# Expert gate moved to a native Silu activation with gates computed in pairs, and part of the scan's C-multiply moved to the Vector engine

A Trainium2 kernel in raw Bass, reviewed for correctness before it was run.

## The reference

~~~python
import numpy as np
import jax
import jax.numpy as jnp
def _softmax(x, axis=-1):
    return jax.nn.softmax(x, axis=axis)
def _gelu(x):
    return jax.nn.gelu(x, approximate=True)
def _silu(x):
    return jax.nn.silu(x)
def _sigmoid(x):
    return jax.nn.sigmoid(x)
def _layernorm(x, axis=-1, eps=1e-05):
    m = jnp.mean(x, axis=axis, keepdims=True)
    v = jnp.var(x, axis=axis, keepdims=True)
    return (x - m) / jnp.sqrt(v + eps)
def _scatter_add(tgt, idx, src, axis=0):
    return tgt.at[idx].add(src)
def _segment_sum(src, seg, n):
    return jax.ops.segment_sum(src, seg, n)
kernel_name = 'mk_prb_d1_jaxref_r4_7eaeff'
def setup_inputs(seed: int=0):
    np.random.seed(seed)
    _w = jnp.asarray
    def _L0_attn_setup():
        import jax, jax.numpy as jnp
        import numpy as np
        EPS = 1e-12
        def _l2norm(t, axis=-1):
            return t / jnp.maximum(jnp.linalg.norm(t, axis=axis, keepdims=True), EPS)
        def _selective_scan(u, delta, A, Bm, Cm, D):
            uT = u.transpose(2, 0, 1)
            dT = delta.transpose(2, 0, 1)
            BT = Bm.transpose(2, 0, 1)
            CT = Cm.transpose(2, 0, 1)
            h0 = jnp.zeros(u.shape[:2] + (A.shape[1],), u.dtype)
            def step(h, inp):
                u_t, d_t, b_t, c_t = inp
                dA = jnp.exp(d_t[..., None] * A)
                h = dA * h + (d_t * u_t)[..., None] * b_t[:, None, :]
                y = jnp.einsum('bdn,bn->bd', h, c_t)
                return (h, y)
            _, ys = jax.lax.scan(step, h0, (uT, dT, BT, CT))
            y = ys.transpose(1, 2, 0)
            return y + D[None, :, None] * u
        key = jax.random.key(seed)
        ks = jax.random.split(key, 8)
        B, N, d_inner, d_state, dt_rank, K = (8, 512, 256, 16, 32, 8)
        x = jax.random.normal(ks[0], (B, N, d_inner), jnp.float32)
        means = jax.random.normal(ks[1], (K, d_inner), jnp.float32)
        prompt_weight = jax.random.normal(ks[2], (d_state, d_inner), jnp.float32) * d_inner ** (-0.5)
        x_proj_weight = jax.random.normal(ks[3], (dt_rank + 2 * d_state, d_inner), jnp.float32) * d_inner ** (-0.5)
        dt_init_std = dt_rank ** (-0.5)
        dt_projs_weight = jax.random.uniform(ks[4], (d_inner, dt_rank), jnp.float32, -dt_init_std, dt_init_std)
        dt = jnp.exp(jax.random.uniform(ks[5], (d_inner,), jnp.float32) * (np.log(0.1) - np.log(0.001)) + np.log(0.001))
        dt = jnp.clip(dt, 0.0001, None)
        dt_projs_bias = dt + jnp.log(-jnp.expm1(-dt))
        A_logs = jnp.log(jnp.broadcast_to(jnp.arange(1, d_state + 1, dtype=jnp.float32), (d_inner, d_state)))
        Ds = jnp.ones((d_inner,), jnp.float32)
        return {'x': x, 'means': means, 'prompt_weight': prompt_weight, 'x_proj_weight': x_proj_weight, 'dt_projs_weight': dt_projs_weight, 'dt_projs_bias': dt_projs_bias, 'A_logs': A_logs, 'Ds': Ds}
    _L0_attn_in = _L0_attn_setup()
    def _L0_ffn_setup():
        import jax, jax.numpy as jnp
        import numpy as np
        B, S, D = (4, 512, 256)
        E, H, TOP_K = (8, 512, 2)
        key = jax.random.key(seed)
        k_x, k_g, k_w1, k_w2, k_w3 = jax.random.split(key, 5)
        s_d = 1.0 / np.sqrt(D)
        s_h = 1.0 / np.sqrt(H)
        return {'x': jax.random.normal(k_x, (B, S, D), dtype=jnp.float32), 'w_gate': jax.random.normal(k_g, (D, E), dtype=jnp.float32) * s_d, 'w1': jax.random.normal(k_w1, (E, D, H), dtype=jnp.float32) * s_d, 'w3': jax.random.normal(k_w3, (E, D, H), dtype=jnp.float32) * s_d, 'w2': jax.random.normal(k_w2, (E, H, D), dtype=jnp.float32) * s_h}
    _L0_ffn_in = _L0_ffn_setup()
    _d = {'L0_attn_x': _L0_attn_in['x'], 'L0_attn_means': _L0_attn_in['means'], 'L0_attn_prompt_weight': _L0_attn_in['prompt_weight'], 'L0_attn_x_proj_weight': _L0_attn_in['x_proj_weight'], 'L0_attn_dt_projs_weight': _L0_attn_in['dt_projs_weight'], 'L0_attn_dt_projs_bias': _L0_attn_in['dt_projs_bias'], 'L0_attn_A_logs': _L0_attn_in['A_logs'], 'L0_attn_Ds': _L0_attn_in['Ds'], 'L0_ffn_w_gate': _L0_ffn_in['w_gate'], 'L0_ffn_w1': _L0_ffn_in['w1'], 'L0_ffn_w3': _L0_ffn_in['w3'], 'L0_ffn_w2': _L0_ffn_in['w2']}
    _x0 = _d['L0_attn_x']
    _d['L0_attn_x'] = jax.random.normal(jax.random.fold_in(jax.random.key(seed), 1), (2, 2048, 256), dtype=_x0.dtype)
    del _x0
    return _d
def reference(L0_attn_x, L0_attn_means, L0_attn_prompt_weight, L0_attn_x_proj_weight, L0_attn_dt_projs_weight, L0_attn_dt_projs_bias, L0_attn_A_logs, L0_attn_Ds, L0_ffn_w_gate, L0_ffn_w1, L0_ffn_w3, L0_ffn_w2):
    def _L0_attn_ref(x, means, prompt_weight, x_proj_weight, dt_projs_weight, dt_projs_bias, A_logs, Ds):
        import jax, jax.numpy as jnp
        import numpy as np
        EPS = 1e-12
        def _l2norm(t, axis=-1):
            return t / jnp.maximum(jnp.linalg.norm(t, axis=axis, keepdims=True), EPS)
        def _selective_scan(u, delta, A, Bm, Cm, D):
            uT = u.transpose(2, 0, 1)
            dT = delta.transpose(2, 0, 1)
            BT = Bm.transpose(2, 0, 1)
            CT = Cm.transpose(2, 0, 1)
            h0 = jnp.zeros(u.shape[:2] + (A.shape[1],), u.dtype)
            def step(h, inp):
                u_t, d_t, b_t, c_t = inp
                dA = jnp.exp(d_t[..., None] * A)
                h = dA * h + (d_t * u_t)[..., None] * b_t[:, None, :]
                y = jnp.einsum('bdn,bn->bd', h, c_t)
                return (h, y)
            _, ys = jax.lax.scan(step, h0, (uT, dT, BT, CT))
            y = ys.transpose(1, 2, 0)
            return y + D[None, :, None] * u
        dt_rank = dt_projs_weight.shape[1]
        d_state = A_logs.shape[1]
        scores = jnp.einsum('bnd,kd->bnk', _l2norm(x), _l2norm(means))
        buckets = jnp.argmax(jax.lax.stop_gradient(scores), axis=-1)
        sort_idx = jnp.argsort(buckets, axis=-1, stable=True)
        inv_idx = jnp.argsort(sort_idx, axis=-1)
        xs = jnp.take_along_axis(x, sort_idx[..., None], axis=1)
        b_sorted = jnp.take_along_axis(buckets, sort_idx, axis=1)
        cluster_prompts = means @ prompt_weight.T
        prompt = cluster_prompts[b_sorted]
        u = xs.transpose(0, 2, 1)
        x_dbl = jnp.einsum('bdl,cd->bcl', u, x_proj_weight)
        dts = x_dbl[:, :dt_rank]
        Bm = x_dbl[:, dt_rank:dt_rank + d_state]
        Cm = x_dbl[:, dt_rank + d_state:] + prompt.transpose(0, 2, 1)
        delta = jax.nn.softplus(jnp.einsum('brl,dr->bdl', dts, dt_projs_weight) + dt_projs_bias[None, :, None])
        A = -jnp.exp(A_logs)
        y = _selective_scan(u, delta, A, Bm, Cm, Ds)
        y = y.transpose(0, 2, 1)
        out = jnp.take_along_axis(y, inv_idx[..., None], axis=1)
        return out
    def _L0_ffn_ref(x, w_gate, w1, w3, w2):
        import jax, jax.numpy as jnp
        import numpy as np
        B, S, D = (4, 512, 256)
        E, H, TOP_K = (8, 512, 2)
        bsz, seq_len, embed_dim = x.shape
        xt = x.reshape(-1, embed_dim)
        T = xt.shape[0]
        logits = xt @ w_gate
        top_logits, sel = jax.lax.top_k(logits, TOP_K)
        probs = jax.nn.softmax(top_logits, axis=-1).astype(x.dtype)
        h = jax.nn.silu(jnp.einsum('td,edh->eth', xt, w1)) * jnp.einsum('td,edh->eth', xt, w3)
        y = jnp.einsum('eth,ehd->etd', h, w2)
        t_idx = jnp.arange(T)
        yk = y[sel.T, t_idx[None, :], :]
        out = jnp.einsum('ktd,tk->td', yk, probs)
        return out.reshape(bsz, seq_len, embed_dim)
    x = L0_attn_x
    xn = _layernorm(x, axis=-1)
    x = x + _L0_attn_ref(xn, L0_attn_means, L0_attn_prompt_weight, L0_attn_x_proj_weight, L0_attn_dt_projs_weight, L0_attn_dt_projs_bias, L0_attn_A_logs, L0_attn_Ds) + _L0_ffn_ref(xn, L0_ffn_w_gate, L0_ffn_w1, L0_ffn_w3, L0_ffn_w2)
    return x
_drawn_inputs = setup_inputs
def setup_inputs(seed=0):
    import zlib
    import numpy as np
    out = dict(_drawn_inputs(seed))
    spreads = {'L0_attn_Ds': (1.0, 0.2)}
    factors = {}
    for name, (base, spread) in spreads.items():
        noise = np.random.default_rng([zlib.crc32(name.encode()), seed]).standard_normal(out[name].shape)
        drawn = base * np.exp(spread * noise) if base else spread * noise
        out[name] = jnp.asarray(drawn.astype(out[name].dtype))
    for name, factor in factors.items():
        out[name] = (out[name] * factor).astype(out[name].dtype)
    return out
~~~

## The kernel before

This version passed the check below.

Parts that the change does not touch are left out, as marked.

~~~python
from contextlib import ExitStack
import concourse.bass as bass
from concourse import mybir
F32 = mybir.dt.float32
U32 = mybir.dt.uint32
I32 = mybir.dt.int32
ALU = mybir.AluOpType
ACT = mybir.ActivationFunctionType
AX = mybir.AxisListType.X
P = 128
BATCH, LEN, D = 2, 2048, 256
TOK = BATCH * LEN
NT = TOK // P
KC = D // P
NB = 8
NS, DTR = 16, 32
NX = DTR + 2 * NS
E, H = 8, 512
HC = H // P
ROWW = D + 1
FT = (2 * TOK) // P + E - 1
FTP = FT + 1
CH = 512
NCH = TOK // CH
CPB = LEN // CH
TPC = CH // P
DG = 32
G = D // DG
NH = 4
RING = 4
UNITS = NCH * G
REST = UNITS + 1
SCAN_UNITS = {3: (0, 1), 6: (2, 3)}
XR, XT, YE = 6, 4, 3
CONST_LOADS, CONST2_LOADS = 5, 8
GRP = 8
NGRP = 2 * NT // GRP
HOT = 3
EARLY = 3
EPS_LN, EPS_NORM = 1e-5, 1e-12
BIG = 3.0e38
def program(nc, x_in, means_in, prompt_in, xproj_in, dtw_in, dtb_in, alog_in, ds_in, gate_in, w1_in, w3_in, w2_in, out):
    with ExitStack() as ctx:
        def sb(name, shape, dt=F32):
            return ctx.enter_context(nc.sbuf_tensor(name, shape, dt))
        def sem(name):
            return ctx.enter_context(nc.semaphore(name))
        def dram(name, shape):
            return nc.dram_tensor(name, shape, F32, kind="Internal").ap()
        xs_d = dram("xs_d", [TOK, D + 1])
        xn_d = dram("xn_d", [TOK + P, D])
        bc_d = dram("bc_d", [NCH, 2 * NS, CH])
        dd_d = dram("dd_d", [NCH * D, 2 * CH])
        ring = sb("ring", [P, RING, NH, CH])
        bc = sb("bc", [P, 2, 2, NH, CH])
        late = sb("late", [P, 2 * 2 * CH + 2 * TPC * D])
# ... lines 57 to 175 left out
        def ps(name, cols):
            return ctx.enter_context(nc.psum_tensor(name, [P, cols], F32))
        pb = ps("pb", 1024)
        fa = [ps("fa0", 512), ps("fa1", 512)]
        fb = [ps("fb0", 512), ps("fb1", 512)]
        pd = fb[1]
        pt = ps("pt", 512)
        py = ps("py", 512)
        pz = py
        rows_ps = [(fa[0][:, :], fb[0][:, :]), (pb[:, 0:512], pb[:, 512:1024])]
        x_ps = [fa[1][:, 0:CH // 2], fa[1][:, CH // 2:CH]]
        inv = py[:, 0:2 * FTP].rearrange("p (a j) -> p a j", a=2)
        delta_ps = [fb[1], pt]
        names = """passed x_in0 x_in1 const_in const2_in pad_ready xn_put w1_in w3_in w2_in ln_stats ln_var ln_sd ln_rows0 ln_rows1
        ln_tr ln_ev ln_mm ln_lgt ln_back skip_ready acc_put pool_const dve_const small_tr small_cp cp_ready norm_sq
        norm_sqrt norm_ready sqrt_v sqrt_done chain masks_ready ranks_ready gap_ready exp_gap probs_ready pos_ready
        ffn_pos_ready pool_step xs_put0 xs_put1 oh_a_done oh_e_done oh_b_done oh_p_done inv_step etab_ready tab_ready aneg_exp xs_in0 xs_in1 pr_tr pr_ut pr_os pr_x
        pr_xd pr_dp0 pr_dp1 pr_dh0 pr_dh1 pr_ab pr_ex pr_ln pr_de pr_du bc_put0 bc_put1 dd_put00 dd_put01 dd_put10
        dd_put11 pr_ids pr_re bc_in dd_in0 dd_in1 exp_done du_put dbu_done scan_done h_ready hc_done sum_done state_cleared y1_done
        ytr_done ya_done hc_last xr_in0 xr_in1 xr_in2 xr_in3 xr_in4 xr_in5 xtr_done xt_done a_done b_done tanh_done s1_done silu_done
        htr_done ht_done w2_done ye_done added""".split()
        S = {n: sem(n) for n in names}
        x_sem = [S["x_in0"], S["x_in1"]]
        dd_in = [S["dd_in0"], S["dd_in1"]]
        xr_in = [S[f"xr_in{k}"] for k in range(XR)]
        block = ctx.enter_context(nc.Block())
        def apart(eng):
            eng.sem_inc(S["passed"], 1)
        def x_turned(j):
            return py if j == 0 else pt if j <= REST else pb
        def experts_by(u):
            return max(0, u)
        LAST_SCANS = UNITS
        def scans_by(u):
            c, g = u // G, u % G
            return 0 if c == 0 else (c - 1) * TPC + sum(len(SCAN_UNITS[k]) for k in SCAN_UNITS if k <= g)
        def unit_of_expert(j):
            return min(j + 1, UNITS - 1)
        def landed_expert(j):
            return 16 * (1 + j + 1 + scans_by(unit_of_expert(j)) + (TPC if j > LAST_SCANS else 0))
        def landed_scan(c, n):
            u = (c + 1) * G + next(k for k in SCAN_UNITS if n in SCAN_UNITS[k])
            return 16 * (1 + experts_by(u - 1) + c * TPC + n + 1)
        @block.sync
        def _(sp):
# ... lines 221 to 223 left out
            with sp.Fori(1, NCH // 2) as i:
                for h in range(2):
                    sp.wait_ge(x_sem[h], 16 * i)
                    apart(sp)
                    sp.dma_start(xin[:, bass.ds(8 * i + 4 * h, TPC), :],
                                 x_v[bass.ds(2 * i + h, 1), :, :, :].rearrange("o p j d -> (o p) j d")).then_inc(x_sem[h], 16)
            def load_up(e, w, src):
                sp.dma_start(w[:, e * KC * H:(e + 1) * KC * H].rearrange("p (k h) -> p k h", k=KC),
                             src[e].rearrange("(k p) h -> p k h", p=P)).then_inc(S["w1_in" if w is w1 else "w3_in"], 16)
            acc_v = out[0:TOK, :].rearrange("(q j p) d -> q p j d", p=P, j=TPC)
            for q in range(NCH):
# ... lines 235 to 245 left out
            def load_sorted(c):
                sp.wait_ge(S[f"xs_put{c // CPB}"], 16 * NT // BATCH)
                if c >= 2:
                    sp.wait_ge(S["pr_tr"], c - 1)
                    sp.wait_ge(S["pr_ids"], c - 1)
                sp.dma_start(prep[c % 2]["xsr"], xs_v[c]).then_inc(S[f"xs_in{c % 2}"], 16)
            def store_dd(c):
# ... lines 253 to 261 left out
            def load_dd(u):
                if u >= 2:
                    sp.wait_ge(S["exp_done"], u - 1)
                    sp.wait_ge(S["du_put"], u - 1)
                for q in range(P // DG):
                    sp.dma_start(dd[DG * q:DG * q + DG, u % 2, :, :].rearrange("p k c -> p (k c)"),
                                 dd_d[u * DG:u * DG + DG, :]).then_inc(dd_in[u % 2], 16)
            def load_bc(c, q):
                for r in range(2):
                    n = r * NS + NH * q
                    src = bc_d[c:c + 1, n:n + NH, :].rearrange("o n c -> o (n c)").to_broadcast([DG, NH * CH])
                    sp.dma_start(bc[DG * q:DG * q + DG, c % 2, r, :, :], src).then_inc(S["bc_in"], 16)
            def load_down(e):
                sp.dma_start(w2[:, e * HC * D:(e + 1) * HC * D].rearrange("p (k d) -> p k d", k=HC),
# ... lines 276 to 313 left out
            for u in range(UNITS):
# ... lines 315 to 317 left out
                if u == 2:
                    for e in range(EARLY, E):
                        load_up(e, w3, w3_in)
                        load_down(e)
                if u == 3:
                    for n in range(KC * 2):
                        sp.wait_ge(S[f"dd_put{n // 2}{n % 2}"], 16 * NCH // 2)
                    for n in range(2):
                        sp.wait_ge(S[f"bc_put{n}"], 32 * NCH // 2)
                if g == 4 and c + 1 < NCH:
                    if c:
                        sp.wait_ge(S["hc_done"], G * c)
                    sp.wait_ge(S["bc_in"], 128 * (c + 1))
                if g >= 4 and c + 1 < NCH:
                    load_bc(c + 1, g - 4)
        @block.gpsimd
        def _(po):
            po.memset(ident[:, :], 0.0).then_inc(S["pool_step"], 1)
            po.memset(fold[:, :], 0.0).then_inc(S["pool_step"], 1)
            po.memset(tri, 1.0).then_inc(S["pool_step"], 1)
            po.wait_ge(S["pool_step"], 3)
            po.affine_select(out=ident[:, :], in_=ident[:, :], compare_op=ALU.not_equal, fill=1.0, base=0,
                             pattern=[[-1, P]], channel_multiplier=1).then_inc(S["pool_const"], 1)
            for q in range(P // DG):
                po.affine_select(out=fold[:, :], in_=fold[:, :], compare_op=ALU.not_equal, fill=1.0, base=-DG * q,
# ... lines 343 to 351 left out
            po.iota(jt, [[1, FTP]], base=0, channel_multiplier=0, allow_small_or_imprecise_dtypes=True).then_inc(S["pool_const"], 1)
            po.iota(c512, [[CH, NCH]], base=0, channel_multiplier=0, allow_small_or_imprecise_dtypes=True).then_inc(S["pool_const"], 1)
            po.iota(iota512[:, :], [[1, CH]], base=0, channel_multiplier=0, allow_small_or_imprecise_dtypes=True).then_inc(S["pool_const"], 1)
            def scatter(dst, index, t, done):
                po.indirect_dma_start(dst[:, :], bass.IndirectOffsetOnAxis(ap=index[:, t:t + 1], axis=0),
                                      row[:, t, 0:dst.shape[1]], None).then_inc(done, 16)
            for i in range(NCH // 2):
                po.wait_ge(S["ln_stats"], i + 1)
# ... lines 360 to 370 left out
            def gather(j):
                if j >= XR:
                    po.wait_ge(S["xtr_done"], j - XR + 1)
                po.indirect_dma_start(xr[j % XR], None, xn_d[:, :],
                                      bass.IndirectOffsetOnAxis(ap=tab.bitcast(U32)[:, j, 0:1], axis=0)).then_inc(xr_in[j % XR], 16)
            def add_expert(j):
                po.wait_ge(S["ye_done"], j + 2)
                po.wait_ge(S["added"], landed_expert(j) - 16)
                po.indirect_dma_start(out[:, :], bass.IndirectOffsetOnAxis(ap=tab.bitcast(U32)[:, j, 0:1], axis=0),
                                      ye[j % YE], None, compute_op=ALU.add).then_inc(S["added"], 16)
            def add_scan(c, n, after):
                po.wait_ge(S["ya_done"], G * (c + 1))
                po.wait_ge(S["added"], after)
                po.indirect_dma_start(out[:, :], bass.IndirectOffsetOnAxis(ap=ids[:, TPC * c + n:TPC * c + n + 1], axis=0),
                                      ya[c % 2][:, n, :], None, compute_op=ALU.add).then_inc(S["added"], 16)
            def multiply(u, states):
                r = ring[:, u % RING, states, :].rearrange("p n c -> p (n c)")
                return po.tensor_tensor(r, r, bc[:, u // G % 2, 1, states, :].rearrange("p n c -> p (n c)"), ALU.mult)
            po.wait_ge(S["xn_put"], 16 * (NCH + 1))
            po.wait_ge(S["pr_tr"], NCH - 1)
            po.wait_ge(S["pr_ids"], NCH - 1)
            po.wait_ge(S["tab_ready"], 1)
            gather(0)
            gather(1)
            for h in range(KC):
                po.wait_ge(S[f"dd_put0{h}"], 16 * NCH // 2)
            for j in range(2, XR):
                gather(j)
            po.wait_ge(S["acc_put"], 16 * NCH)
            for u in range(UNITS):
                c, g = u // G, u % G
                j = u - 1
                if j >= 0:
                    gather(j + XR)
                scans = SCAN_UNITS.get(g, ()) if c else ()
                split = 1 if scans else NH // 2
                po.wait_ge(S["h_ready"], u + 1)
                done = multiply(u, slice(0, split))
                for n in scans:
                    add_scan(c - 1, n, landed_scan(c - 1, scans[0]) - 16)
                if u < UNITS - 1:
                    done = multiply(u, slice(split, NH))
                elif split < NH // 2:
                    done = multiply(u, slice(split, NH // 2))
                done.then_inc(S["hc_done"], 1)
                if j >= 0:
                    add_expert(j)
            for j in range(UNITS - 1, FT):
                if j + XR < FT:
                    gather(j + XR)
                add_expert(j)
                if j == LAST_SCANS:
                    for n in range(TPC):
                        add_scan(NCH - 1, n, landed_expert(j))
            po.wait_ge(S["added"], landed_expert(FT - 1))
        @block.scalar
        def _(ac):
            for group, name in ((((mnat, means_in), (pnat, prompt_in), (xpnat, xproj_in),
                                  (dtnat, dtw_in.rearrange("(k p) r -> p k r", p=P)),
                                  (wg[:, :, NB:2 * NB], gate_in.rearrange("(k p) e -> p k e", p=P))), "const_in"),
                                ((*((dtb[:, k:k + 1], dtb_in[P * k:P * k + P].rearrange("(p o) -> p o", o=1))
                                    for k in range(KC)),
                                  *((dcol[:, k:k + 1], ds_in[P * k:P * k + P].rearrange("(p o) -> p o", o=1)) for k in range(KC)),
                                  *((aneg[DG * q:DG * q + DG, :].rearrange("p (g n) -> p g n", g=G),
                                     alog_in.rearrange("(g d) (q n) -> q d g n", d=DG, n=NH)[q])
                                    for q in range(P // DG))), "const2_in")):
                for dst, src in group:
                    ac.dma_start(dst, src).then_inc(S[name], 16)
            ac.wait_ge(S["const_in"], 16 * CONST_LOADS)
            ac.wait_ge(S["norm_sq"], 1)
# ... lines 441 to 465 left out
            ac.wait_ge(S["sqrt_v"], 1)
            ac.activation(rn, var, ACT.Sqrt, scale=float(D)).then_inc(S["sqrt_done"], 1)
            ac.preload_act_table_set("natural_log_exp_and_others")
            ac.wait_ge(S["gap_ready"], 1)
# ... lines 470 to 493 left out
            def softplus_exp(c):
                for h in range(KC):
                    e = prep[c % 2]["el"][h]
                    ac.wait_ge(S["pr_ab"], KC * c + h + 1)
                    ac.activation(e, e, ACT.Exp, scale=-1.0).then_inc(S["pr_ex"], 1)
            def softplus_ln(c):
                for h in range(KC):
# ... lines 501 to 503 left out
            def exps(u):
                ac.wait_ge(dd_in[u % 2], 64 * (u // 2 + 1))
                if u == 0:
                    ac.wait_ge(S["pr_tr"], NCH)
                    ac.wait_ge(S["pr_ids"], NCH)
                    ac.wait_ge(S["pr_du"], KC * (NCH - 2))
                elif u == 1:
# ... lines 511 to 513 left out
                elif u == 2:
                    ac.wait_ge(S["dd_put11"], 16 * NCH // 2)
                if u >= RING:
                    ac.wait_ge(S["sum_done"], u - RING + 1)
                g = u % G
                for n in range(NH):
                    ins = ac.activation(ring[:, u % RING, n, :], dd[:, u % 2, 0, :], ACT.Exp,
                                        scale=aneg[:, NH * g + n:NH * g + n + 1])
                ins.then_inc(S["exp_done"], 1)
            def put_du(u):
                if u:
                    ac.wait_ge(S["dbu_done"], 2 * u)
                else:
                    ac.wait_ge(dd_in[0], 64)
                    ac.wait_ge(S["pr_re"], KC * NCH)
                ac.copy(pd[:, :], dd[:, u % 2, 1, :]).then_inc(S["du_put"], 1)
            def take_y(u):
                c, g = u // G, u % G
                ac.wait_ge(S["ytr_done"], u + 1)
                if u + 1 < UNITS:
                    ac.wait_ge(S["sum_done"], u + 2)
                if g == 0 and c >= 2:
                    ac.wait_ge(S["added"], landed_scan(c - 2, TPC - 1))
                ac.copy(ya[c % 2][:, :, DG * g:DG * g + DG], pz[:, 384:512].rearrange("p (j d) -> p j d", j=TPC)).then_inc(S["ya_done"], 1)
            def take_sum(u):
                ac.wait_ge(S["sum_done"], u + 1)
                if u:
                    ac.wait_ge(S["ytr_done"], u)
                ac.copy(y1[:, :], pz[:, 256:384]).then_inc(S["y1_done"], 1)
            def evac_xt(j):
                ac.wait_ge(S["xtr_done"], j + 1)
                if j == 2:
                    ac.wait_ge(S["dd_put00"], 16 * NCH // 2)
                ac.copy(xt[j % XT], x_turned(j)[:, 0:D]).then_inc(S["xt_done"], 1)
            def weigh(g):
                ac.wait_ge(S["oh_b_done"], g + 1)
                for t in range(GRP):
                    at = GRP * g + t
                    ins = ac.activation(oh_b[g % HOT][:, t, 1, :], oh_b[g % HOT][:, t, 1, :], ACT.Copy,
                                        scale=prf[:, at // NT, at % NT:at % NT + 1])
                ins.then_inc(S["oh_p_done"], 1)
            for g in range(NGRP - 2):
# ... lines 556 to 559 left out
            for c in range(NCH):
                if c + 1 < NCH:
                    take_u(c + 1)
                softplus_abs(c)
                softplus_exp(c)
                if c + 1 < NCH:
                    take_x(c + 1)
                else:
                    evac_xt(0)
                softplus_ln(c)
                if c == 0:
                    weigh(NGRP - 1)
            ac.wait_ge(S["aneg_exp"], 2)
            def tanh(j):
                ac.wait_ge(S["a_done"], j + 1)
                ac.activation(sg[:, j % 2, :], fa[j % 2][:, :], ACT.Tanh, scale=0.5).then_inc(S["tanh_done"], 1)
            def evac_ht(j):
                ac.wait_ge(S["htr_done"], j + 1)
                if j == 0:
                    ac.wait_ge(S["bc_put0"], 32 * NCH // 2)
                ac.copy(ht, pt[:, :]).then_inc(S["ht_done"], 1)
            def evac_y(j):
                ac.wait_ge(S["w2_done"], j + 1)
                if j >= YE:
                    ac.wait_ge(S["added"], landed_expert(j - YE))
                elif j == 2:
                    ac.wait_ge(S["dd_put01"], 16 * NCH // 2)
                ac.activation(ye[j % YE], py[:, 0:D], ACT.Copy, scale=tab[:, j, 1:2]).then_inc(S["ye_done"], 1)
            ac.sem_inc(S["ye_done"], 1)
            put_du(0)
            exps(0)
            tanh(0)
            evac_xt(1)
            exps(1)
            for j in range(1, FT):
                u = j
                tanh(j)
                if u < UNITS:
                    put_du(u)
                evac_ht(j - 1)
                if 3 <= u < UNITS + 3:
                    take_y(u - 3)
                if 2 <= u < UNITS + 2:
                    take_sum(u - 2)
                if j + 1 < FT:
                    evac_xt(j + 1)
                if u + 1 < UNITS:
                    exps(u + 1)
                evac_y(j - 1)
            evac_ht(FT - 1)
            evac_y(FT - 1)
        @block.vector
        def _(ve):
            chained = [0]
            def link(ins, base=0):
                chained[0] += 1
                ins.then_inc(S["chain"], 1)
                ve.wait_ge(S["chain"], base + chained[0])
            ve.memset(wg[:, :, 2 * NB:DG], 0.0)
            ve.memset(pad, 0.0).then_inc(S["pad_ready"], 1)
            ve.memset(ones, 1.0)
            ve.memset(state[:, :], 0.0)
            link(ve.memset(cpT[:, :], 0.0))
            ve.engine_nop().then_inc(S["dve_const"], 1)
            ve.wait_ge(S["const_in"], 16 * CONST_LOADS)
            ve.tensor_tensor_reduce(mjunk, mnat, mnat, 1.0, 0.0, ALU.mult, ALU.add, msum).then_inc(S["norm_sq"], 1)
            ve.wait_ge(S["norm_sqrt"], 1)
            link(ve.tensor_scalar(mrec, mrec, EPS_NORM, None, ALU.max))
            link(ve.reciprocal(mrec, mrec))
            ve.tensor_scalar(mnrm, mnat, mrec, None, ALU.mult).then_inc(S["norm_ready"], 1)
            before_ln = chained[0]
            LN_LINKS = 7
            with ve.Fori(0, NCH // 2) as i:
# ... lines 633 to 644 left out
                ve.tensor_copy(mean[:, bass.ds(q8, 2 * TPC)], mv[:, :, 0])
                ve.tensor_scalar(rt, mv[:, :, 1], EPS_LN, None, ALU.add).then_inc(S["ln_var"], 1)
                ve.wait_ge(S["ln_var"], i + 1)
                ve.wait_ge(S["ln_sd"], i + 1)
# ... lines 649 to 652 left out
                link(ve.tensor_tensor(rs, rs, sd, ALU.mult), base)
                ve.tensor_copy(rstd[:, bass.ds(q8, 2 * TPC)], rs).then_inc(S["ln_stats"], 1)
                for t in range(TPC):
                    ve.tensor_scalar(row[:, bass.ds(q8 + t, 1), 0:D].rearrange("p o d -> p (o d)"),
# ... lines 657 to 664 left out
            for k in range(KC):
                ve.tensor_scalar(skip[:, P * k:P * k + P], ident[:, :], dcol[:, k:k + 1], None, ALU.mult).then_inc(S["skip_ready"], 1)
            ve.wait_ge(S["ln_rows1"], NT // 2)
            def over_k(v):
# ... lines 669 to 753 left out
            ve.wait_ge(S["aneg_exp"], 1)
            ve.tensor_scalar(aneg[:, :], aneg[:, :], -1.0, None, ALU.mult).then_inc(S["aneg_exp"], 1)
            def one_hots(g):
                at = GRP * g % NT
# ... lines 758 to 776 left out
            def take_ids(c):
                ve.wait_ge(S[f"xs_in{c % 2}"], 16 * (c // 2 + 1))
                ve.tensor_copy(ids[:, TPC * c:TPC * c + TPC], prep[c % 2]["xsr"].bitcast(U32)[:, :, D]).then_inc(S["pr_ids"], 1)
            def prepare(c):
                buf = prep[c % 2]
                if c + 1 < NCH:
                    take_ids(c + 1)
                for h in range(KC):
# ... lines 785 to 787 left out
                    ve.tensor_scalar(buf["dd"][h][:, 0, :], delta_ps[h][:, :], dtb[:, h:h + 1], 0.0, ALU.add,
                                     ALU.max).then_inc(S["pr_re"], 1)
                if c == 0:
                    expert_table()
                if c + 2 < NCH:
                    cluster_rows(c + 2)
                for h in range(KC):
                    n = KC * c + h
                    delta, du = buf["dd"][h][:, 0, :], buf["dd"][h][:, 1, :]
                    ve.wait_ge(S["pr_ln"], n + 1)
                    ve.wait_ge(S["pr_re"], n + 1)
                    ve.tensor_tensor(delta, delta, buf["el"][h], ALU.add).then_inc(S["pr_de"], 1)
                    ve.wait_ge(S["pr_de"], n + 1)
                    ve.wait_ge(S["pr_ut"], KC * (c + 1))
                    ve.tensor_tensor(du, delta, ut[c % 3][:, h, :], ALU.mult).then_inc(S["pr_du"], 1)
            def half_unit(u, half2):
                c, g = u // G, u % G
                if half2 == 0:
                    ve.wait_ge(S["du_put"], u + 1)
                    if g == 0:
                        ve.wait_ge(S["bc_in"], 128 * (c + 1))
                if u or half2:
                    ve.wait_ge(S["scan_done"], 4 * u + 2 * half2)
                ve.tensor_tensor(pb[:, :].rearrange("p (n c) -> p n c", n=2),
                                 pd[:, :].rearrange("p (o c) -> p o c", o=1).to_broadcast([P, 2, CH]),
                                 bc[:, c % 2, 0, 2 * half2:2 * half2 + 2, :], ALU.mult).then_inc(S["dbu_done"], 1)
                ve.wait_ge(S["dbu_done"], 2 * u + half2 + 1)
                if half2 == 0:
                    ve.wait_ge(S["exp_done"], u + 1)
                for m in range(2):
                    n = 2 * half2 + m
                    r = ring[:, u % RING, n, :]
                    ve.tensor_tensor_scan(r, r, pb[:, CH * m:CH * m + CH], state[:, NH * g + n:NH * g + n + 1],
                                          ALU.mult, ALU.add).then_inc(S["scan_done"], 1)
            def keep_states(u):
                g = u % G
                ve.wait_ge(S["scan_done"], 4 * u + 4)
                ve.tensor_reduce(state[:, NH * g:NH * g + NH], ring[:, u % RING, :, CH - 1:CH], AX, ALU.max).then_inc(S["h_ready"], 1)
            def expert_table():
                last = NB - 1
                link(ve.tensor_tensor(ge[:, :, 0:last], jt.rearrange("p (j o) -> p j o", o=1).to_broadcast([1, FTP, last]),
                                      ct[0:1, 0:last].rearrange("p (o k) -> p o k", o=1).to_broadcast([1, FTP, last]), ALU.is_ge))
                link(ve.tensor_reduce(etf, ge[:, :, 0:last], AX, ALU.add))
                ve.tensor_copy(etab[:, :], etf).then_inc(S["etab_ready"], 1)
            for g in range(NGRP):
                one_hots(g)
                if g in (4, 6):
                    cluster_rows(g // 2 - 2)
                if g == NGRP - 2:
                    take_ids(0)
            for c in range(NCH):
                prepare(c)
                if c == 1:
                    slot_table()
            def silu(j):
                ve.wait_ge(S["tanh_done"], j + 1)
                t = sg[:, j % 2, :]
                ve.scalar_tensor_tensor(t, t, 1.0, fa[j % 2][:, :], ALU.add, ALU.mult).then_inc(S["s1_done"], 1)
                ve.wait_ge(S["s1_done"], j + 1)
                ve.wait_ge(S["b_done"], j + 1)
                ve.scalar_tensor_tensor(t, t, 0.5, fb[0][:, :], ALU.mult, ALU.mult).then_inc(S["silu_done"], 1)
            for u in range(UNITS):
                if u:
                    silu(u)
                half_unit(u, 0)
                if u == 0:
                    silu(u)
                half_unit(u, 1)
                keep_states(u)
                if u + 1 == G * CPB:
                    ve.wait_ge(S["h_ready"], u + 1)
                    ve.memset(state[:, :], 0.0).then_inc(S["state_cleared"], 1)
                    ve.wait_ge(S["state_cleared"], 1)
            last_u = UNITS - 1
            ve.wait_ge(S["h_ready"], UNITS)
            r = ring[:, last_u % RING, NH // 2:NH, :].rearrange("p n c -> p (n c)")
            ve.tensor_tensor(r, r, bc[:, last_u // G % 2, 1, NH // 2:NH, :].rearrange("p n c -> p (n c)"),
                             ALU.mult).then_inc(S["hc_last"], 1)
            for j in range(UNITS, FT):
                silu(j)
        @block.tensor
        def _(pe):
# ... lines 870 to 872 left out
            for k in range(KC):
                cols = slice(P * k, P * k + P)
                pe.transpose(pt[:, NX * k:NX * k + NX], xpnat[:, cols], ident[0:NX, 0:NX])
                pe.transpose(pt[:, 128 + NB * k:136 + NB * k], mnrm[:, cols], ident[0:NB, 0:NB])
# ... lines 877 to 932 left out
            def project(c):
# ... lines 934 to 939 left out
                for k in range(KC + 1):
                    lhs, rhs = (xprojT[:, k, :], ut[c % 3][:, k, :]) if k < KC else (cpT[:, :], buf["osort"])
                    for to, tokens in halves:
                        ins = pe.matmul(x_ps[c % 2][to, :], lhs, rhs[:, tokens], start=(k == 0), stop=(k == KC),
                                        tile_position=(0, to.start))
                ins.then_inc(S["pr_x"], 1)
            def project_delta(c):
                pe.wait_ge(S["pr_xd"], c + 1)
                for turn, done in ((0, "pr_dh"), (1, "pr_dp")):
                    for h in range(KC):
                        n = (h + turn) % 2
                        at = NX * n
                        if turn == 0 and c:
                            pe.wait_ge(S["pr_re"], KC * (c - 1) + h + 1)
                        if turn == 1:
                            pe.wait_ge(S[f"pr_dh{h}"], c + 1)
                        pe.matmul(delta_ps[h][:, CH // 2 * n:CH // 2 * n + CH // 2], dtwT[at:at + DTR, P * h:P * h + P],
                                  prep[c % 2]["xd"][at:at + DTR, :], start=True, stop=True,
                                  tile_position=(at, 0)).then_inc(S[f"{done}{h}"], 1)
            def fold_states(u):
                pe.wait_ge(S["hc_done"], u + 1)
                if u + 1 == UNITS:
                    pe.wait_ge(S["hc_last"], 1)
                if u:
                    pe.wait_ge(S["y1_done"], u)
                for n in range(NH):
                    for q in range(TPC):
                        ins = pe.matmul(pz[DG * q:DG * q + DG, 256:384], fold[:, :], ring[:, u % RING, n, P * q:P * q + P],
                                        start=(n == 0), stop=(n == NH - 1), tile_position=(0, DG * q))
                ins.then_inc(S["sum_done"], 1)
            def turn_y(u):
                pe.wait_ge(S["y1_done"], u + 1)
                if u:
                    pe.wait_ge(S["ya_done"], u)
                pe.transpose(pz[:, 384:512], y1[:, :], ident[:, :]).then_inc(S["ytr_done"], 1)
            def invert(g):
                pe.wait_ge(S["oh_a_done"], g + 1)
# ... lines 977 to 985 left out
            for c in range(NCH):
# ... lines 987 to 990 left out
                if c < 2:
                    invert(NGRP - 2 + c)
            def turn_x(j):
                pe.wait_ge(xr_in[j % XR], 16 * (j // XR + 1))
                if j > REST:
                    pe.wait_ge(S["scan_done"], NH * UNITS)
                    pe.wait_ge(S["xt_done"], j)
                for k in range(KC):
                    ins = pe.transpose(x_turned(j)[:, P * k:P * k + P], xr[j % XR][:, P * k:P * k + P],
                                       ident[:, :])
                ins.then_inc(S["xtr_done"], 1)
            def expert_of(j):
                return pe.value_load(etab[0:1, j:j + 1], min_val=0, max_val=E - 1)
            def expert_landed(name, j, e):
                if j <= G:
                    pe.wait_ge(S[name], e * 16 + 16)
                    apart(pe)
            def turn_h(j):
                pe.wait_ge(S["silu_done"], j + 1)
                for k in range(HC):
                    ins = pe.transpose(pt[:, P * k:P * k + P], sg[:, j % 2, P * k:P * k + P], ident[:, :])
                ins.then_inc(S["htr_done"], 1)
            def up(j, e):
                pe.wait_ge(S["xt_done"], j + 1)
                for w, dst, done in ((w1, fa[j % 2], S["a_done"]), (w3, fb[0], S["b_done"])):
                    if w is w3:
                        expert_landed("w3_in", j, e)
                        if j:
                            pe.wait_ge(S["silu_done"], j)
                        if j >= REST:
                            turn_h(j - 1)
                    for k in range(KC):
                        ins = pe.matmul(dst[:, :], xt[j % XT][:, P * k:P * k + P],
                                        w[:, bass.ds(e * (KC * H) + H * k, H)], start=(k == 0), stop=(k == KC - 1))
                    ins.then_inc(done, 1)
            def down(j, e):
                for k in range(KC):
                    pe.matmul(py[:, P * k:P * k + P], xt[j % XT][:, P * k:P * k + P], skip[:, P * k:P * k + P], start=(k == 0),
                              stop=False)
                expert_landed("w2_in", j, e)
                pe.wait_ge(S["ht_done"], j + 1)
                for k in range(HC):
                    ins = pe.matmul(py[:, 0:D], ht[:, P * k:P * k + P],
                                    w2[:, bass.ds(e * (HC * D) + D * k, D)], start=False, stop=(k == HC - 1))
                ins.then_inc(S["w2_done"], 1)
            pe.wait_ge(S["w1_in"], 16 * E)
            pe.wait_ge(S["skip_ready"], KC)
            pe.wait_ge(S["tab_ready"], 1)
            turn_x(0)
            e_down = expert_of(0)
            pe.wait_ge(S["pr_ut"], KC * (NCH - 1))
            up(0, e_down)
            pe.wait_ge(S["pr_ab"], KC * NCH)
            pe.wait_ge(S["pr_re"], KC * NCH)
            pe.wait_ge(S["pr_xd"], NCH)
            turn_x(1)
            e_up = expert_of(1)
            for j in range(1, FT):
                u = j
                if j == G + 1:
                    pe.wait_ge(S["w3_in"], 16 * E)
                    pe.wait_ge(S["w2_in"], 16 * E)
                up(j, e_up)
                e_next = expert_of(j + 1) if j + 1 < FT else None
                if j < REST:
                    turn_h(j - 1)
                pe.wait_ge(S["ye_done"], j)
                if 3 <= u < UNITS + 3:
                    turn_y(u - 3)
                if 2 <= u < UNITS + 2:
                    fold_states(u - 2)
                pe.wait_ge(S["ht_done"], j)
                if j + 1 < FT:
                    turn_x(j + 1)
                if 3 <= u < UNITS + 3:
                    pe.wait_ge(S["ya_done"], u - 2)
                if 2 <= u < UNITS + 2:
                    pe.wait_ge(S["y1_done"], u - 1)
                down(j - 1, e_down)
                e_down, e_up = e_up, e_next
            turn_h(FT - 1)
            pe.wait_ge(S["ye_done"], FT)
            down(FT - 1, e_down)
_INS = ["L0_attn_x", "L0_attn_means", "L0_attn_prompt_weight", "L0_attn_x_proj_weight", "L0_attn_dt_projs_weight",
        "L0_attn_dt_projs_bias", "L0_attn_A_logs", "L0_attn_Ds", "L0_ffn_w_gate", "L0_ffn_w1", "L0_ffn_w3", "L0_ffn_w2"]
_OUTS = [((TOK + P, D), "float32")]
def kernel(**inputs):
    import numpy as _np
    import concourse.bacc as _bacc
    from concourse import mybir as _mybir
    from concourse.bass_utils import run_bass_kernel_spmd as _run
    nc = _bacc.Bacc("TRN2", target_bir_lowering=False, num_devices=1)
    arrays, args = {}, []
    for name in _INS:
        a = _np.ascontiguousarray(inputs[name])
        arrays[f"in_{name}_dram"] = a
        args.append(nc.dram_tensor(f"in_{name}_dram", a.shape, _mybir.dt.from_np(a.dtype), kind="ExternalInput").ap())
    for i, (shape, dtype) in enumerate(_OUTS):
        dt = _mybir.dt.from_np(_np.dtype(dtype))
        args.append(nc.dram_tensor(f"out_{i}_dram", shape, dt, kind="ExternalOutput").ap())
# ... lines 1091 to 1095 left out
~~~

## The change

The expert gate becomes one `ACT.Silu` on ScalarE and one Vector multiply, in place of a Tanh and two Vector instructions. From `SINGLE` on, gates are computed two experts at a time, so that the Silu and Exp table sets alternate once per pair of units. To feed this, the token transposes run two experts ahead. Vector also takes the last `SHARE` columns of each unit's product with C off GpSimd, announced through `hd_done`.

~~~diff
--- before.py
+++ after.py
@@ -28,9 +28,11 @@
 G = D // DG
 NH = 4
 RING = 4
 UNITS = NCH * G
-REST = UNITS + 1
+REST = UNITS + 2
+SINGLE = 3
+SHARE = 256
 SCAN_UNITS = {3: (0, 1), 6: (2, 3)}
 XR, XT, YE = 6, 4, 3
 CONST_LOADS, CONST2_LOADS = 5, 8
 GRP = 8
@@ -190,10 +192,10 @@
         ln_tr ln_ev ln_mm ln_lgt ln_back skip_ready acc_put pool_const dve_const small_tr small_cp cp_ready norm_sq
         norm_sqrt norm_ready sqrt_v sqrt_done chain masks_ready ranks_ready gap_ready exp_gap probs_ready pos_ready
         ffn_pos_ready pool_step xs_put0 xs_put1 oh_a_done oh_e_done oh_b_done oh_p_done inv_step etab_ready tab_ready aneg_exp xs_in0 xs_in1 pr_tr pr_ut pr_os pr_x
         pr_xd pr_dp0 pr_dp1 pr_dh0 pr_dh1 pr_ab pr_ex pr_ln pr_de pr_du bc_put0 bc_put1 dd_put00 dd_put01 dd_put10
-        dd_put11 pr_ids pr_re bc_in dd_in0 dd_in1 exp_done du_put dbu_done scan_done h_ready hc_done sum_done state_cleared y1_done
-        ytr_done ya_done hc_last xr_in0 xr_in1 xr_in2 xr_in3 xr_in4 xr_in5 xtr_done xt_done a_done b_done tanh_done s1_done silu_done
+        dd_put11 pr_ids pr_re bc_in dd_in0 dd_in1 exp_done du_put dbu_done scan_done h_ready hd_done hc_done sum_done state_cleared y1_done
+        ytr_done ya_done hc_last xr_in0 xr_in1 xr_in2 xr_in3 xr_in4 xr_in5 xtr_done xt_done a_done b_done gate_done silu_done
         htr_done ht_done w2_done ye_done added""".split()
         S = {n: sem(n) for n in names}
         x_sem = [S["x_in0"], S["x_in1"]]
         dd_in = [S["dd_in0"], S["dd_in1"]]
@@ -326,8 +328,9 @@
                         sp.wait_ge(S[f"bc_put{n}"], 32 * NCH // 2)
                 if g == 4 and c + 1 < NCH:
                     if c:
                         sp.wait_ge(S["hc_done"], G * c)
+                        sp.wait_ge(S["hd_done"], G * c)
                     sp.wait_ge(S["bc_in"], 128 * (c + 1))
                 if g >= 4 and c + 1 < NCH:
                     load_bc(c + 1, g - 4)
         @block.gpsimd
@@ -382,11 +385,11 @@
                 po.wait_ge(S["ya_done"], G * (c + 1))
                 po.wait_ge(S["added"], after)
                 po.indirect_dma_start(out[:, :], bass.IndirectOffsetOnAxis(ap=ids[:, TPC * c + n:TPC * c + n + 1], axis=0),
                                       ya[c % 2][:, n, :], None, compute_op=ALU.add).then_inc(S["added"], 16)
-            def multiply(u, states):
-                r = ring[:, u % RING, states, :].rearrange("p n c -> p (n c)")
-                return po.tensor_tensor(r, r, bc[:, u // G % 2, 1, states, :].rearrange("p n c -> p (n c)"), ALU.mult)
+            def multiply(u, cols):
+                r = ring[:, u % RING, :, :].rearrange("p n c -> p (n c)")[:, cols]
+                return po.tensor_tensor(r, r, bc[:, u // G % 2, 1, :, :].rearrange("p n c -> p (n c)")[:, cols], ALU.mult)
             po.wait_ge(S["xn_put"], 16 * (NCH + 1))
             po.wait_ge(S["pr_tr"], NCH - 1)
             po.wait_ge(S["pr_ids"], NCH - 1)
             po.wait_ge(S["tab_ready"], 1)
@@ -404,15 +407,13 @@
                     gather(j + XR)
                 scans = SCAN_UNITS.get(g, ()) if c else ()
                 split = 1 if scans else NH // 2
                 po.wait_ge(S["h_ready"], u + 1)
-                done = multiply(u, slice(0, split))
+                done = multiply(u, slice(0, split * CH))
                 for n in scans:
                     add_scan(c - 1, n, landed_scan(c - 1, scans[0]) - 16)
                 if u < UNITS - 1:
-                    done = multiply(u, slice(split, NH))
-                elif split < NH // 2:
-                    done = multiply(u, slice(split, NH // 2))
+                    done = multiply(u, slice(split * CH, NH * CH - SHARE))
                 done.then_inc(S["hc_done"], 1)
                 if j >= 0:
                     add_expert(j)
             for j in range(UNITS - 1, FT):
@@ -569,11 +570,13 @@
                 softplus_ln(c)
                 if c == 0:
                     weigh(NGRP - 1)
             ac.wait_ge(S["aneg_exp"], 2)
-            def tanh(j):
+            def gate(j):
                 ac.wait_ge(S["a_done"], j + 1)
-                ac.activation(sg[:, j % 2, :], fa[j % 2][:, :], ACT.Tanh, scale=0.5).then_inc(S["tanh_done"], 1)
+                if j >= 2:
+                    ac.wait_ge(S["htr_done"], j - 1)
+                ac.activation(sg[:, j % 2, :], fa[j % 2][:, :], ACT.Silu).then_inc(S["gate_done"], 1)
             def evac_ht(j):
                 ac.wait_ge(S["htr_done"], j + 1)
                 if j == 0:
                     ac.wait_ge(S["bc_put0"], 32 * NCH // 2)
@@ -587,26 +590,38 @@
                 ac.activation(ye[j % YE], py[:, 0:D], ACT.Copy, scale=tab[:, j, 1:2]).then_inc(S["ye_done"], 1)
             ac.sem_inc(S["ye_done"], 1)
             put_du(0)
             exps(0)
-            tanh(0)
+            gate(0)
             evac_xt(1)
+            ac.preload_act_table_set("exp_and_others")
             exps(1)
             for j in range(1, FT):
                 u = j
-                tanh(j)
+                first = j < SINGLE or j % 2
+                if first:
+                    ac.preload_act_table_set("silu_and_others")
+                    gate(j)
                 if u < UNITS:
                     put_du(u)
                 evac_ht(j - 1)
+                if first:
+                    if j >= SINGLE:
+                        gate(j + 1)
+                    if u + 1 < UNITS:
+                        ac.preload_act_table_set("exp_and_others")
                 if 3 <= u < UNITS + 3:
                     take_y(u - 3)
                 if 2 <= u < UNITS + 2:
                     take_sum(u - 2)
-                if j + 1 < FT:
-                    evac_xt(j + 1)
+                ahead = j + 1 if j < SINGLE else j + 2
+                if ahead < FT:
+                    evac_xt(ahead)
                 if u + 1 < UNITS:
                     exps(u + 1)
                 evac_y(j - 1)
+                if j == SINGLE - 1:
+                    evac_xt(j + 2)
             evac_ht(FT - 1)
             evac_y(FT - 1)
         @block.vector
         def _(ve):
@@ -839,17 +854,20 @@
                 prepare(c)
                 if c == 1:
                     slot_table()
             def silu(j):
-                ve.wait_ge(S["tanh_done"], j + 1)
+                ve.wait_ge(S["gate_done"], j + 1)
+                ve.wait_ge(S["b_done"], j + 1)
                 t = sg[:, j % 2, :]
-                ve.scalar_tensor_tensor(t, t, 1.0, fa[j % 2][:, :], ALU.add, ALU.mult).then_inc(S["s1_done"], 1)
-                ve.wait_ge(S["s1_done"], j + 1)
-                ve.wait_ge(S["b_done"], j + 1)
-                ve.scalar_tensor_tensor(t, t, 0.5, fb[0][:, :], ALU.mult, ALU.mult).then_inc(S["silu_done"], 1)
+                ve.tensor_tensor(t, t, fb[0][:, :], ALU.mult).then_inc(S["silu_done"], 1)
+            def share(u):
+                ve.wait_ge(S["h_ready"], u + 1)
+                r = ring[:, u % RING, NH - 1, CH - SHARE:CH]
+                ve.tensor_tensor(r, r, bc[:, u // G % 2, 1, NH - 1, CH - SHARE:CH], ALU.mult).then_inc(S["hd_done"], 1)
             for u in range(UNITS):
                 if u:
                     silu(u)
+                    share(u - 1)
                 half_unit(u, 0)
                 if u == 0:
                     silu(u)
                 half_unit(u, 1)
@@ -959,8 +977,10 @@
             def fold_states(u):
                 pe.wait_ge(S["hc_done"], u + 1)
                 if u + 1 == UNITS:
                     pe.wait_ge(S["hc_last"], 1)
+                else:
+                    pe.wait_ge(S["hd_done"], u + 1)
                 if u:
                     pe.wait_ge(S["y1_done"], u)
                 for n in range(NH):
                     for q in range(TPC):
@@ -1006,24 +1026,28 @@
                     pe.wait_ge(S[name], e * 16 + 16)
                     apart(pe)
             def turn_h(j):
                 pe.wait_ge(S["silu_done"], j + 1)
+                ahead = j + 2 if j + 1 <= SINGLE else j + 3
+                pe.wait_ge(S["xt_done"], min(ahead, FT))
                 for k in range(HC):
                     ins = pe.transpose(pt[:, P * k:P * k + P], sg[:, j % 2, P * k:P * k + P], ident[:, :])
                 ins.then_inc(S["htr_done"], 1)
-            def up(j, e):
+            def up(j, e, w, dst, done):
+                for k in range(KC):
+                    ins = pe.matmul(dst[:, :], xt[j % XT][:, P * k:P * k + P],
+                                    w[:, bass.ds(e * (KC * H) + H * k, H)], start=(k == 0), stop=(k == KC - 1))
+                ins.then_inc(done, 1)
+            def up_gate(j, e):
                 pe.wait_ge(S["xt_done"], j + 1)
-                for w, dst, done in ((w1, fa[j % 2], S["a_done"]), (w3, fb[0], S["b_done"])):
-                    if w is w3:
-                        expert_landed("w3_in", j, e)
-                        if j:
-                            pe.wait_ge(S["silu_done"], j)
-                        if j >= REST:
-                            turn_h(j - 1)
-                    for k in range(KC):
-                        ins = pe.matmul(dst[:, :], xt[j % XT][:, P * k:P * k + P],
-                                        w[:, bass.ds(e * (KC * H) + H * k, H)], start=(k == 0), stop=(k == KC - 1))
-                    ins.then_inc(done, 1)
+                if j >= 2:
+                    pe.wait_ge(S["gate_done"], j - 1)
+                up(j, e, w1, fa[j % 2], S["a_done"])
+            def up_value(j, e):
+                expert_landed("w3_in", j, e)
+                if j:
+                    pe.wait_ge(S["silu_done"], j)
+                up(j, e, w3, fb[0], S["b_done"])
             def down(j, e):
                 for k in range(KC):
                     pe.matmul(py[:, P * k:P * k + P], xt[j % XT][:, P * k:P * k + P], skip[:, P * k:P * k + P], start=(k == 0),
                               stop=False)
@@ -1038,36 +1062,50 @@
             pe.wait_ge(S["tab_ready"], 1)
             turn_x(0)
             e_down = expert_of(0)
             pe.wait_ge(S["pr_ut"], KC * (NCH - 1))
-            up(0, e_down)
+            up_gate(0, e_down)
+            up_value(0, e_down)
             pe.wait_ge(S["pr_ab"], KC * NCH)
             pe.wait_ge(S["pr_re"], KC * NCH)
             pe.wait_ge(S["pr_xd"], NCH)
             turn_x(1)
             e_up = expert_of(1)
             for j in range(1, FT):
                 u = j
+                e_next = expert_of(j + 1) if j + 1 < FT else None
                 if j == G + 1:
                     pe.wait_ge(S["w3_in"], 16 * E)
                     pe.wait_ge(S["w2_in"], 16 * E)
-                up(j, e_up)
-                e_next = expert_of(j + 1) if j + 1 < FT else None
-                if j < REST:
+                if j < SINGLE:
+                    up_gate(j, e_up)
+                    up_value(j, e_up)
+                    turn_h(j - 1)
+                elif j % 2:
+                    up_gate(j, e_up)
+                    turn_h(j - 1)
+                    up_gate(j + 1, e_next)
+                    up_value(j, e_up)
+                else:
+                    up_value(j, e_up)
                     turn_h(j - 1)
                 pe.wait_ge(S["ye_done"], j)
                 if 3 <= u < UNITS + 3:
                     turn_y(u - 3)
                 if 2 <= u < UNITS + 2:
                     fold_states(u - 2)
                 pe.wait_ge(S["ht_done"], j)
-                if j + 1 < FT:
-                    turn_x(j + 1)
+                ahead = j + 1 if j < SINGLE else j + 2
+                if ahead < FT:
+                    turn_x(ahead)
                 if 3 <= u < UNITS + 3:
                     pe.wait_ge(S["ya_done"], u - 2)
                 if 2 <= u < UNITS + 2:
                     pe.wait_ge(S["y1_done"], u - 1)
                 down(j - 1, e_down)
+                if j == SINGLE - 1:
+                    pe.wait_ge(S["xt_done"], j + 2)
+                    turn_x(j + 2)
                 e_down, e_up = e_up, e_next
             turn_h(FT - 1)
             pe.wait_ge(S["ye_done"], FT)
             down(FT - 1, e_down)
~~~

## The check

The check is the build for the chip, then a run in the instruction-level simulator with its race detector on. The run must end, and the outputs must be finite and agree with the reference within bounds. The ways it can end:

A. it passes
B. a data race: two accesses to the same memory (SBUF, PSUM or DRAM) that nothing orders, a PSUM bank conflict among them
C. a semaphore race: a wait that different increments can meet, or an increment or clear that is not ordered with a wait and can change what the wait sees
D. deadlock or hang: instructions wait on each other for ever, whether the build finds the cycle, the simulator stops, or the run times out
E. NaN or inf turns up in an output or on the way
F. wrong values: finite, but they differ from the reference by more than the check allows
G. a read of memory that was never written or still holds another tile's data, or an access out of bounds
H. the build refuses the kernel: no space, an operand or instruction that the hardware rules do not allow, or a check of the builder such as low-precision accumulation
I. the chip stops the program with an error

## The review, before the run

Constants: FT = 71, UNITS = 64, REST = 66, SINGLE = 3.

**Gate pairing.** TensorE issues `up_gate` for 0, 1, 2, then (3,4) up to (69,70). ScalarE's `gate` follows the same order, and 70 closes a pair. `up_gate(j)` overwrites `fa[j % 2]` after `gate_done >= j - 1`, so `gate(j-2)` has read it. `gate(j)` overwrites `sg[j % 2]` after `htr_done >= j - 1`, so `turn_h(j-2)` has read it. `up_value(j)` waits for `silu_done >= j` before it refills `fb[0]`. All safe.

**Shared multiply.** GpSimd stops at column 4·512 − 256 = 1792. `share` covers state 3, columns 256:512, which is 1792:2048. `share(u)` waits for `h_ready >= u + 1`, so `keep_states` has read column 511. `fold_states` waits for both `hc_done` and `hd_done`. There are 63 shares (0..62); unit 63 uses `hc_last` over states 2 and 3. The `bc` reload waits for `hd_done >= G * c`, at most 48. Safe.

**Buffers `xt` and `xr`.** `evac_xt(j+2)` replaces `xt[(j-2) % 4]`. Its last reader, `down(j-2)`, precedes `turn_x(j+2)` on TensorE. Gathers wait for `xtr_done`. Safe.

**Tail.** `turn_x(67)` is the first into `pb`, in trip 65, after `scan_done >= 256`. Later ones wait for `xt_done >= j`. Safe.

**Deadlock.** In an odd trip, `gate(j+1)` needs `up_gate(j+1)`, which needs `evac_xt(j+1)` from ScalarE trip j−1. `hd_done` for `fold_states(j-2)` comes from Vector unit j−1, ahead of that unit's scan. No cycle found.

**PSUM bank `pt`.** This place deserves the least trust. Both `turn_x` (experts 1 to 66) and `turn_h` write it, and ScalarE empties it with `evac_xt` and `evac_ht`. `turn_x` follows `ht_done`, which is right.

The old `turn_h(j-1)` followed `up(j)`, whose `xt_done >= j + 1` covered the only transposed tile outstanding. Now `turn_h` carries its own wait: `ahead = j + 2 if j + 1 <= SINGLE else j + 3`.

| Loop trip | Last `turn_x` into `pt` | `xt_done` needed | `xt_done` waited for |
|---|---|---|---|
| 1 | 1 | 2 | 2 |
| 2 | 2 | 3 | 3 |
| 3 | 4 | 5 | 4 |
| 4 | 5 | 6 | 6 |

Trip 2 ends with `if j == SINGLE - 1:` and issues a second `turn_x(4)`. Trip 3 calls `turn_h(2)`. There 2 + 1 <= 3 holds, so it waits only for `xt_done >= 4`, which is `evac_xt(3)`.

The other waits on TensorE between the two writes do not help:
- `up_gate(3)` waits for `xt_done >= 4` and `gate_done >= 2`.
- `silu_done >= 3` follows from `gate(2)`, at the start of ScalarE's trip 2.
- `up_gate(4)` would wait for `xt_done >= 5`, but it comes after `turn_h(2)`.

ScalarE runs `evac_xt(4)` last in trip 2, behind `exps(3)` and `evac_y(1)`. So the read of `pt[:, 0:256]` and the write of `pt[:, 0:512]` are unordered. Only timing separates them. The Trainium skill's PSUM page says that a TensorE write meeting a ScalarE read in the same bank and quadrant is a collision, and the hardware does not arbitrate it. Stricter waiting would not deadlock: `evac_xt(4)` depends on nothing after `turn_x(4)`. The boundary should be `< SINGLE`.

**Numerics and build.** Silu times the up projection matches the reference. fp32 widths and shapes agree. The semaphore count is unchanged: two names out, two in. The set name `silu_and_others` is not confirmed by anything shown, a small build risk. `gate_done` and `hd_done` each have a single incrementing engine.

Chances: A 8%, B 82%, C 1%, D 3%, E 1%, F 2%, G 1%, H 2%, I 0%.
Forecast: B

## The result

The version failed with a data race.

~~~text
PsumBankConflict: PSUM bank conflict (core 0): Activation READ(pt) and the earlier PE WRITE(pt) both use PSUM bank 6, partitions 0-31, and nothing orders them: the earlier instruction is PE instruction #426 and engine Activation is only synchronized with PE instructions through #420. Two engines may not access one 2048-byte PSUM bank within the same 32-partition quadrant at the same time, reads included and whether or not their bytes overlap (here partitions 0-127 on PE and 0-127 on Activation): the bank is one single-ported RAM per partition and the hardware does not arbitrate. On trn2 the NEFF runs to completion and NRT reports TRAINIUM_NC_ERROR_TYPE_PSUM_COLLISION (NRT_EXEC_COMPLETED_WITH_ERR, code 1004), a colliding read can return corrupted data and a colliding Activation or DVE write is mostly dropped; measured for every pairing of a PE write, an Activation read or write and a DVE read or write in one block, clean across quadrants and across banks. Order the two with a semaphore wait, or put them on different banks. (neuron-cc's scheduler fences such pairs, in a pass concourse does not run; Tile serializes the accesses to each PSUM bank.)
Prior Instruction I-6477 :  PE Matmult out=[dt.float32@pt_set+384:[[512, 128], [1, 128]]] in=[dt.float32@ident_set:[[128, 128], [1, 128]], dt.float32@pool_set+1408:[[5128, 128], [1, 128]]] start_tensor_calc=True stop_tensor_calc=True is_transpose=True tile_size=(128, 128) tile_position=(0, 0)  update:S[htr_done]++1
Current Instruction I-2274 : ACT TensorCopy wait:S[xtr_done]>=5 out=[dt.float32@pool_set+512:[[5128, 128], [1, 256]]] in=[dt.float32@pt_set:[[512, 128], [1, 256]]]  update:S[xt_done]++1
~~~

## The repair

A later version passed the same check. Against the failing version:

~~~diff
--- before.py
+++ after.py
@@ -1021,19 +1021,19 @@
                 ins.then_inc(S["xtr_done"], 1)
             def expert_of(j):
                 return pe.value_load(etab[0:1, j:j + 1], min_val=0, max_val=E - 1)
             def expert_landed(name, j, e):
                 if j <= G:
                     pe.wait_ge(S[name], e * 16 + 16)
                     apart(pe)
             def turn_h(j):
                 pe.wait_ge(S["silu_done"], j + 1)
-                ahead = j + 2 if j + 1 <= SINGLE else j + 3
+                ahead = j + 2 if j + 1 < SINGLE else j + 3
                 pe.wait_ge(S["xt_done"], min(ahead, FT))
                 for k in range(HC):
                     ins = pe.transpose(pt[:, P * k:P * k + P], sg[:, j % 2, P * k:P * k + P], ident[:, :])
                 ins.then_inc(S["htr_done"], 1)
             def up(j, e, w, dst, done):
                 for k in range(KC):
                     ins = pe.matmul(dst[:, :], xt[j % XT][:, P * k:P * k + P],
                                     w[:, bass.ds(e * (KC * H) + H * k, H)], start=(k == 0), stop=(k == KC - 1))
                 ins.then_inc(done, 1)
~~~

## Why

In the expert phase, PSUM tensor `pt` has two kinds of writer on TensorE: `turn_x(j)` for experts 1 to 66 and `turn_h(j)`. ScalarE empties it with `evac_xt` and `evac_ht`. A `turn_h` must therefore wait until `evac_xt` has read the last `turn_x` result. In the changed kernel `turn_h` guards this itself:

`ahead = j + 2 if j + 1 <= SINGLE else j + 3`
`pe.wait_ge(S["xt_done"], min(ahead, FT))`

`evac_xt` runs in expert order and each call adds one, so `xt_done >= k + 1` means that `evac_xt(k)` has finished.

The transposes run one expert ahead in trips 1 and 2 and two ahead from trip 3. The crossover is at the end of trip 2. After `turn_x(3)` and `down(1)`, the branch `if j == SINGLE - 1:` waits for `xt_done >= 4` and issues `turn_x(4)`. From there TensorE runs:

1. `turn_x(4)`: two transposes into `pt`, the second raising `xtr_done` to 5.
2. Trip 3, `up_gate(3)`: two matmuls into `fa[1]`, behind `xt_done >= 4` and `gate_done >= 2`.
3. `turn_h(2)`: since 2 + 1 <= 3, it waits for `xt_done >= 4`, already met, and writes all 512 columns of `pt`.

On ScalarE, `evac_xt(4)` is the last call of trip 2, behind `exps(3)` and `evac_y(1)`. It takes `xt_done` from 4 to 5. The value 4 says only that `evac_xt(3)` is done, so nothing orders `turn_h(2)` after `evac_xt(4)`. The other wait in `turn_h(2)`, `silu_done >= 3`, depends on `gate(2)` at the start of ScalarE's trip 2 and does not cover the later read.

The message fits. `wait:S[xtr_done]>=5` belongs to `evac_xt(4)`. The PE instruction updates `htr_done` and writes `pt` at column 384, so it is the fourth transpose of a `turn_h`. ScalarE had already waited for `htr_done >= 2` in `evac_ht(1)`, which leaves `turn_h(2)`. If #420 is the second transpose of `turn_x(4)`, then two matmuls and four transposes end at #426, provided waits and the register load are not numbered.

The repair changes one line, to `j + 1 < SINGLE`. The wait values become:

| call | before | after |
|---|---|---|
| `turn_h(0)` | 2 | 2 |
| `turn_h(1)` | 3 | 3 |
| `turn_h(2)` | 4 | 5 |
| `turn_h(3)` | 6 | 6 |

Only `turn_h(2)` changes. The value 5 is reached by the increment attached to the `evac_xt(4)` copy, so the write into `pt` starts after the read has completed. This is a cure: it adds the missing order between the two accesses.

It closes no cycle. `evac_xt(4)` needs `turn_x(4)`, which stands before `turn_h(2)` on TensorE. Ahead of it on ScalarE, `evac_y(1)` needs `down(1)`, which is also earlier. The repaired version passed.

The Silu activation, the table preloads, `share`, `hd_done` and the new `multiply` columns are unchanged by the repair and have no part in the fault.

The evidence does not settle whether `evac_xt(4)` read overwritten data in the simulated run. The message calls the PE write the earlier one, but no output values are shown. It also does not settle how often a chip would lose the race.

## On a chip

Yes, depending on timing: the Trainium skill's PSUM page says that a TensorE write and a ScalarE read of one bank and quadrant at the same time raise `PSUM_COLLISION`, and that the colliding read returns wrong data. By the code, if `turn_h(2)` finishes before `evac_xt(4)` starts, there is no collision, but `xt[0]` receives columns of the transposed hidden tile in place of expert tile 4. No chip run is shown.

## The review in hindsight

The review named the fault before the run, down to the pair of calls and the missing count. The deciding step was the table that set, trip by trip, the last `turn_x` into `pt` against the `xt_done` value that `turn_h` waits for. The row for trip 3 reads 5 needed and 4 waited for.

It then closed the other routes by which the order might have come about: `up_gate(3)`, `silu_done >= 3`, and `up_gate(4)`, which stands after `turn_h(2)`. It placed `evac_xt(4)` last in ScalarE's trip 2. Its proposed boundary, `< SINGLE`, is the line of the repair, and its argument that a stricter wait would not deadlock agrees with the passing run.

Its doubt about the name `silu_and_others` did not come true: the build accepted it.

## What to carry to other kernels

When a change lengthens a prefetch distance, tabulate for each trip the last write into the shared PSUM bank and the count that the next writer waits for, above all at the trip where the distance changes. A wait that used to cover the only outstanding tile can be one short once an extra tile is put in flight in that bank. A formula with a boundary such as `<=` should be evaluated at the boundary itself and on both sides of it.
